# A change to a kernel

A Trainium2 kernel in raw Bass. Each change is traced through the code before it is run; then its result is given, and at the end why.

## The inputs

From the reference program:

~~~python
kernel_name = 'mk_perceiver_d2_seqx_r8_e2c65c'
~~~

The reference program's inputs, by name, type and shape:

~~~text
x: float32 [4, 128, 128]
ctx_1024: float32 [4, 2048, 128]
L0_xattn_Wq: float32 [128, 128]
L0_xattn_bq: float32 [128]
L0_xattn_Wk: float32 [128, 128]
L0_xattn_bk: float32 [128]
L0_xattn_Wv: float32 [128, 128]
L0_xattn_bv: float32 [128]
L0_xattn_Wo: float32 [128, 128]
L0_xattn_bo: float32 [128]
L0_attn_W_in: float32 [128, 512]
L0_attn_conv_w: float32 [256, 1, 4]
L0_attn_conv_b: float32 [256]
L0_attn_W_x: float32 [256, 40]
L0_attn_W_dt: float32 [8, 256]
L0_attn_b_dt: float32 [256]
L0_attn_A_log: float32 [256, 16]
L0_attn_D: float32 [256]
L0_attn_W_out: float32 [256, 128]
L0_ffn_w_gate: float32 [512, 128]
L0_ffn_w_up: float32 [512, 128]
L0_ffn_w_down: float32 [128, 512]
L1_xattn_Wg: float32 [128, 128]
L1_xattn_bg: float32 [128]
L1_xattn_Wo: float32 [128, 128]
L1_xattn_bo: float32 [128]
L1_attn_w_qkv: float32 [384, 128]
L1_attn_w_proj: float32 [128, 128]
L1_attn_b_proj: float32 [128]
L1_attn_rel_bias_table: float32 [32, 16]
L1_ffn_W1: float32 [512, 128]
L1_ffn_b1: float32 [512]
L1_ffn_W2: float32 [128, 512]
L1_ffn_b2: float32 [128]
~~~

## The kernel

This version passes the check below. Parts that the changes do not touch are left out, as marked.

~~~python
from contextlib import ExitStack
import concourse.bass as bass
from concourse import mybir
ALU = mybir.AluOpType
ACT = mybir.ActivationFunctionType
F32 = mybir.dt.float32
BF16 = mybir.dt.bfloat16
AX = mybir.AxisListType.X
P = 128
NB = 4
D = 128
T = NB * P
NH, HD = 16, 8
HG = 4
NG = NH // HG
KEYS = 2048
NC = KEYS // P
DH = 2
NS = 16
# ... lines 20 to 27 left out
HIGHEST = 3.4e38
ROUND = 12582912.0
INV255 = 1.0 / 255.0
INV127 = 1.0 / 127.0
BC = 2 * NS
DBC = 3 * BC + DTR
EARLY = [("x", T), ("ident", P), ("wqT", D), ("wkT", D), ("wvT", D)]
COLS = [("bq", 1), ("bk", 1), ("bv", 1), ("head_mask", HG), ("conv_b", DH), ("b_dt", DH), ("d_skip", DH),
        ("a_log", DH * NS), ("b1", IC), ("bg", 1), ("one_hot", BC), ("woT", D), ("head_rows", D)]
LATE = [("w_in", 4 * P), ("w_x", DH * DBC), ("w_dt", DH * P), ("w_out", DH * D), ("w_gateT", INNER),
# ... lines 38 to 51 stand in the diff
def places(fields):
    at, out = 0, {}
# ... lines 54 to 57 left out
def two_layers(nc, early, cols, late, rows, ctx_T, taps, ctx, out):
    st = ExitStack()
    with st:
        def sb(name, shape, dt=F32):
            return st.enter_context(nc.sbuf_tensor(name, shape, dt))
# ... lines 63 to 73 left out
        def C(name, i=0, n=1):
            return cols_sb[:, co[name][0] + i:co[name][0] + i + n]
        def L(name):
            return late_sb[:, la[name][0]:la[name][1]]
        def row(name):
            return rows_sb[:, ROWS.index(name), :]
        ident = E("ident")
        ctx_T_sb = sb("ctx_T_sb", [P, NB, NC, P])
        ctx_sb = sb("ctx_sb", [P, NB, NC, D])
        bias_vec = sb("bias_vec", [NH, 2 * P])
# ... lines 84 to 90 stand in the diff
        lnv = sb("lnv", [P, NB])
        rstd = sb("rstd", [P, NB])
        xn = sb("xn", [P, NB, D])
        xn_T = sb("xn_T", [P, T])
        ones = sb("ones", [P, P])
        eps_col = sb("eps_col", [P, 1])
        round_col = sb("round_col", [P, 1])
# ... lines 98 to 104 stand in the diff
        row_sum = sb("row_sum", [P, 2, NH])
        inv_sum = sb("inv_sum", [P, 2, NH])
        inv_T = sb("inv_T", [NH, P])
        o_T = sb("o_T", [P, P])
        attn_T = sb("attn_T", [P, 2, P])
        region = sb("region", [P, REGION])
        used = {}
        def turn(branch, shape, dt=F32, at=None):
            size = 1
            for n in shape:
                size *= n
            words = size if dt == F32 else size // 2
            at = used.get(branch, 0) if at is None else at
            used[branch] = at + words
            assert used[branch] <= REGION, (branch, used[branch])
            flat = region[:, at:at + words]
            if dt != F32:
                flat = flat.bitcast(dt)
            if len(shape) == 1:
                return flat
            names = "abcdef"[:len(shape)]
            return flat.rearrange(f"p ({' '.join(names)}) -> p {' '.join(names)}", **dict(zip(names, shape)))
        decay = turn("ssm", [NDA, T])
        wz = turn("heads", [2, HG, NG, HG, HD], at=used["ssm"])
        u = turn("ssm", [DH, T])
        gate = turn("ssm", [DH, T])
        bc_parts = sb("bc_parts", [3 * BC, T], BF16)
        delta = turn("ssm", [DH, T])
        du = turn("ssm", [DH, T])
        a_neg = sb("a_neg", [P, DH, NS])
# ... lines 135 to 142 left out
        c_sb = turn("ssm", [2, T])
        read = turn("ssm", [3, T])
        skip = turn("skip", [DH, P], at=loop_at + 12 * T)
        y2 = turn("ssm", [DH, T])
        w_red = sb("w_red", [P, 5])
# ... lines 148 to 154 stand in the diff
        w_pair = sb("w_pair", [2, 1])
        w_diag = sb("w_diag", [2, 2])
# ... lines 157 to 175 left out
        neg_biased = turn("self", [3, HG, P])
# ... lines 177 to 188 left out
        rel_bias = turn("gated", [NH, P])
# ... lines 190 to 196 left out
        h_T = turn("mlp", [IC, T])
        h_r1 = turn("mlp", [IC, T])
        h_r2 = turn("mlp", [IC, T])
# ... lines 200 to 218 stand in the diff
        S = {n: sem("s_" + n) for n in names}
        ctx_T_in = [sem(f"s_ctx_T_in{b}") for b in range(NB)]
        ctx_T_rest_in = sem("s_ctx_T_rest_in")
        ctx_in = [sem(f"s_ctx_in{b}") for b in range(NB)]
        def done(ins, name):
            return ins.then_inc(S[name], 1)
        block = st.enter_context(nc.Block())
        @block.sync
        def _(sp_):
            sp_.dma_start(early_sb[:, :], early).then_inc(S["early_in"], 16)
            for half, here in ((slice(0, NC // 2), ctx_T_in[0]), (slice(NC // 2, NC), ctx_T_rest_in)):
                sp_.dma_start(ctx_T_sb[:, 0, half, :], ctx_T[0][:, half, :]).then_inc(here, 16)
            sp_.dma_start(cols_sb[:, :], cols).then_inc(S["cols_in"], 16)
            for b in range(1, NB):
                sp_.dma_start(ctx_T_sb[:, b, :, :], ctx_T[b]).then_inc(ctx_T_in[b], 16)
            sp_.dma_start(rows_sb[:, :, :].rearrange("p r d -> p (r d)"),
                          rows.partition_broadcast(P)).then_inc(S["rows_in"], 16)
# ... lines 236 to 241 left out
            sp_.dma_start(skewed, bias_vec[:, None, 0:REL].to_broadcast([NH, P, REL])).then_inc(S["bias_out"], 16)
            sp_.wait_ge(S["bias_out"], 16)
            sp_.wait_ge(S["x_ready"], 3 * NB)
            by_query = bass.AP(bias_dram, P - 1, [[REL + 1, P], [P * (REL + 2), NH], [1, P]])
            sp_.dma_start(rel_bias[:, :, :], by_query).then_inc(S["bias_in"], 16)
            for b in range(NB):
                sp_.wait_ge(S["x_ready"], 5 * NB + b + 1)
                sp_.dma_start(out[b], X[6][:, b, :]).then_inc(S["stored"], 16)
            sp_.wait_ge(S["stored"], 16 * NB)
        @block.gpsimd
        def _(pool):
            steps = [0]
            def link(ins):
                done(ins, "pool_step")
                steps[0] += 1
                pool.wait_ge(S["pool_step"], steps[0])
            done(pool.memset(ones[:, :], 1.0), "ones_set")
            link(pool.memset(wz[:, :, :, :, :, :].rearrange("p i j g k d -> p (i j g k d)"), 0.0))
            pool.wait_ge(S["early_in"], 16)
            for i, name in enumerate(("wkT", "wvT")):
# ... lines 262 to 267 stand in the diff
            def add_bias(i, name):
                pool.wait_ge(S["rows_in"], 16)
                if i:
                    pool.wait_ge(S["x_ready"], NB * i)
                else:
                    pool.wait_ge(S["early_in"], 16)
                done(pool.tensor_tensor(xb[:, :, :], X[i], row(name)[:, None, :].to_broadcast([P, NB, D]), ALU.add),
                     "xb_ready")
# ... lines 276 to 281 stand in the diff
            def quantise_weight(i):
# ... lines 283 to 290 left out
            pool.wait_ge(S["delta"], DH)
            pool.wait_ge(S["u"], DH * len(SSM_GROUPS))
            done(pool.tensor_tensor(du[:, 1, :], delta[:, 1, :], u[:, 1, :], ALU.mult), "du_rest")
            for k in range(NS * DH):
                n = k // DH
                pool.wait_ge(S["state"], k + 1)
                pool.wait_ge(S["c_sb"], n + 1)
# ... lines 298 to 306 left out
        def _(act):
            steps = [0]
            def link(ins):
                done(ins, "act_step")
                steps[0] += 1
                act.wait_ge(S["act_step"], steps[0])
# ... lines 313 to 316 left out
            def copy_xn_T(n, b):
                act.wait_ge(S["xnT"], NB * n + b + 1)
                dst = xn_pad[:, b, CONV - 1:] if n == 1 else xn_T[:, b * P:b * P + P]
# ... lines 320 to 336 stand in the diff
                for hf in range(DH):
                    shared = conv_at[0][0] == conv_at[1][0]
                    act.wait_ge(S["conv_ps"], DH * i + (DH if shared else hf + 1))
                    at, col = conv_at[hf]
                    done(act.activation(u[:, hf, b0 * P:b1 * P], bank[at][:, col:col + n], ACT.Silu,
                                        bias=C("conv_b", hf)), "u")
            def gates(i):
# ... lines 344 to 346 left out
                done(act.activation(gate[:, :, b0 * P:b1 * P],
# ... lines 348 to 362 stand in the diff
                        act.wait_ge(S["neg_max"], w + 1)
                        if w >= 4:
# ... lines 365 to 381 stand in the diff
                        done(act.activation(o_T[:, :], bank[5][:, 0:P], ACT.Copy), "o_sb")
                    if due(t, RSTD) is not None:
# ... lines 384 to 393 stand in the diff
            act.wait_ge(S["early_in"], 16)
            act.wait_ge(S["eps_set"], 1)
            for b in range(NB):
                rsqrt_var(0, b)
# ... lines 398 to 404 stand in the diff
            a_rates = a_neg[:, :, :].rearrange("p a n -> p (a n)")
            link(act.activation(a_rates, C("a_log", 0, DH * NS), ACT.Exp))
# ... lines 407 to 420 left out
            for hf in range(DH):
                act.wait_ge(S["dt_ps"], hf + 1)
                done(act.activation(sp[:, hf, 0, :], bank[4 + hf][:, :], ACT.Abs, bias=C("b_dt", hf)), "sp_abs")
            for hf in range(DH):
                act.wait_ge(S["sp_abs"], hf + 1)
                link(act.activation(sp[:, hf, 2, :], sp[:, hf, 0, :], ACT.Exp, scale=-1.0))
                done(act.activation(sp[:, hf, 1, :], sp[:, hf, 2, :], ACT.Ln, bias=1.0), "sp_exp")
            def copy_c(n):
                act.wait_ge(S["c_ps"], n + 1)
# ... lines 430 to 432 left out
            act.wait_ge(S["a_neg"], 1)
            for k in range(NS * DH):
# ... lines 435 to 437 left out
                if n == 0:
                    act.wait_ge(S["delta"], hf + 1)
# ... lines 440 to 442 left out
                src = delta[:, hf, :].rearrange("p (b t) -> p b t", b=NB)[:, :, 1:]
# ... lines 444 to 449 left out
            for b in range(NB):
                act.wait_ge(S["q_mul"], b // 2 + 1)
                done(act.activation(q_rnd[:, b, :], xn[:, b, :], ACT.Identity, scale=q_mul[:, b:b + 1],
                                    bias=round_col[:, :]), "q_rnd")
# ... lines 454 to 528 left out
            for c in range(IC):
                act.wait_ge(S["hid_ps"], c + 1)
                done(act.activation(h_T[:, c, :], bank[c][:, :], ACT.Gelu, scale=zs[:, 0, 5:6],
                                    bias=C("b1", c)), "hid_sb")
# ... lines 533 to 537 left out
        def _(dve):
            steps = [0]
            def link(ins):
                done(ins, "dve_step")
                steps[0] += 1
                dve.wait_ge(S["dve_step"], steps[0])
# ... lines 544 to 549 left out
            def moments(i, b):
                if i:
                    dve.wait_ge(S["x_ready"], NB * (i - 1) + b + 1)
# ... lines 553 to 563 left out
            def place_values(b, src):
                src = src.rearrange("p (g j d) -> p g j d", g=NG, j=HG)
# ... lines 566 to 574 stand in the diff
                                       apply_absolute_value=True), "w_red")
            def weight_sums():
# ... lines 577 to 580 left out
                done(dve.tensor_scalar(w_diag[:, :], ident[0:2, 0:2], w_pair[:, 0:1], None, ALU.mult), "w_diag")
            def weight_inverses():
# ... lines 583 to 639 stand in the diff
                        dve.wait_ge(S["spread_ps"], v + 1)
                        if v >= 2:
                            dve.wait_ge(S["proj"], v - 1)
                        done(dve.tensor_tensor(attn_T[:, v % 2, :], o_T[:, :], bank[7][:, P:2 * P], ALU.mult), "attn")
                    if due(t, ADD) is not None:
# ... lines 645 to 654 stand in the diff
                            token_extremes(due(t, NORM))
                    if due(t, INVERSE) is not None:
                        v = ph * NB + due(t, INVERSE)
                        dve.wait_ge(S["probs"], 4 * v + 4)
# ... lines 659 to 661 left out
                    if due(t, INVERSE_T) is not None:
                        v = ph * NB + due(t, INVERSE_T)
                        dve.wait_ge(S["invT_ps"], v + 1)
# ... lines 665 to 672 stand in the diff
                        weight_sums()
                    if ph == 0 and t == WEIGHTS + 6:
# ... lines 675 to 689 left out
            def affine_bounds(i, w):
                z = zs[:, i, :]
                at = mark(dve.tensor_scalar(z[:, 7:8], rng[:, i, 1:2], z[:, 1:2], ROUND, ALU.mult, ALU.add))
                done(dve.tensor_tensor(z[:, 5:6], z[:, 0:1], w_scale[:, w:w + 1], ALU.mult), "z_out")
                after(at)
                link(dve.tensor_scalar(z[:, 2:3], z[:, 7:8], ROUND, ROUND + 255.0, ALU.max, ALU.min))
                link(dve.tensor_scalar(z[:, 3:4], z[:, 2:3], -1.0, 2.0 * ROUND, ALU.mult, ALU.add))
# ... lines 697 to 708 stand in the diff
                link(dve.tensor_tensor(bc_rest[0:end, :], rest[0:end, :], bc_parts[0:end, :], ALU.subtract))
                done(dve.tensor_copy(bc_parts[0:end, :], bc_rest[0:end, :]), "bc_parts")
                dve.wait_ge(S["bc_parts"], 1 if end > BC else 2)
            for hf in range(DH):
                dve.wait_ge(S["sp_abs"], hf + 1)
                ins = dve.tensor_scalar(du[:, hf, :], bank[4 + hf][:, :], C("b_dt", hf), 0.0, ALU.add, ALU.max)
            link(ins)
            def steps_of(hf):
                dve.wait_ge(S["sp_exp"], hf + 1)
                done(dve.tensor_tensor(delta[:, hf, :], du[:, hf, :], sp[:, hf, 1, :], ALU.add), "delta")
                dve.wait_ge(S["delta"], hf + 1)
                if hf == 0:
                    dve.wait_ge(S["u"], DH * (len(SSM_GROUPS) - 1) + 1)
                    done(dve.tensor_tensor(du[:, 0, :], delta[:, 0, :], u[:, 0, :], ALU.mult), "du")
            def drive(k):
                n, hf = k // DH, k % DH
                dve.wait_ge(S["b_ps"], n + 1)
# ... lines 726 to 730 left out
            dve.wait_ge(S["du"], 1)
            drive(0)
            for k in range(NS * DH):
                if k == 1:
                    dve.wait_ge(S["du_rest"], 1)
# ... lines 736 to 750 left out
                done(dve.tensor_tensor(X[2][:, b, :], bank[b][:, 0:P], X[1][:, b, :], ALU.add), "x_ready")
                moments(2, b)
            def token_steps(src, size, step, inv, mul, pair, ready, between=()):
                cols = slice(2 * pair, 2 * pair + 2)
                between = list(between) + [None] * 3
                at = mark(dve.tensor_reduce(size[:, cols], src[:, cols, :], AX, ALU.max, apply_absolute_value=True))
# ... lines 757 to 759 left out
                at = mark(dve.tensor_scalar(step[:, cols], size[:, cols], 1e-5, None, ALU.max))
# ... lines 761 to 763 left out
                at = mark(dve.reciprocal(inv[:, cols], step[:, cols]))
# ... lines 765 to 775 left out
            dve.wait_ge(S["w_scaled"], 1)
# ... lines 777 to 815 left out
            def finish_gated(b):
# ... lines 817 to 820 left out
                dve.wait_ge(S["xb_ready"], 2)
# ... lines 822 to 829 left out
            for b in range(NB):
# ... lines 831 to 843 left out
                if b >= 1:
# ... lines 845 to 851 stand in the diff
            range_of_all(0)
# ... lines 853 to 881 left out
            at = clip(order[0])
            for i in range(IC):
# ... lines 884 to 886 left out
                at = following
            dve.wait_ge(S["xb_ready"], 4)
# ... lines 889 to 894 left out
        def _(pe):
            def mm(dst, lhsT, rhs, start=True, stop=True):
                return pe.matmul(dst, lhsT, rhs, start=start, stop=stop)
            def turn_xn(i, n, b):
                pe.wait_ge(S["xn"], NB * i + b + 1)
# ... lines 900 to 909 stand in the diff
                done(pe.transpose(turned_xn(n, b), xn[:, b, :], ident), "xnT")
# ... lines 911 to 932 stand in the diff
                mm(bank[6][:, 0:3], ones[:, :], w_red[:, 0:3])
                pe.transpose(bank[6][0:2, P:2 * P], w_red[:, 3:5], ident)
# ... lines 935 to 938 left out
            def channels(i, part):
                b0, b1, conv_at, (gate_bank, at) = SSM_GROUPS[i]
                n = (b1 - b0) * P
                pe.wait_ge(S["xnT_sb"], NB + b1)
# ... lines 943 to 950 left out
                for j in range(CONV):
# ... lines 952 to 995 stand in the diff
                        pe.wait_ge(S["inv_sum"], v + 1)
                        if b >= 1:
# ... lines 998 to 1014 stand in the diff
                                         v_heads[:, b, j, g].rearrange("p k d -> p (k d)"),
                                         probs_T[:, (4 * v + g) % (2 * NG), j, :], j == 0, j == HG - 1)
# ... lines 1017 to 1037 stand in the diff
                        spread_maxima()
            pe.wait_ge(S["ones_set"], 1)
# ... lines 1040 to 1052 stand in the diff
                channels(2, part)
            for i, (b0, b1, _, _) in enumerate(SSM_GROUPS):
                cols = slice(b0 * P, b1 * P)
# ... lines 1056 to 1060 left out
            pe.wait_ge(S["dt_sb"], 1)
# ... lines 1062 to 1064 left out
            pe.wait_ge(S["bc_parts"], 2)
            pe.wait_ge(S["consts"], 2)
            def spread(n):
# ... lines 1068 to 1073 left out
                if n >= 1:
                    pe.wait_ge(S["c_sb"], n)
# ... lines 1076 to 1079 left out
            pe.wait_ge(S["skip"], DH)
# ... lines 1081 to 1117 left out
            def down(b):
                pe.wait_ge(S["w_quant"], 3)
                pe.wait_ge(S["hqT_sb"], b + 1)
                if b >= 2:
                    pe.wait_ge(S["x_ready"], 2 * NB + b - 1)
# ... lines 1123 to 1145 left out
            def gated_queries(b):
                pe.wait_ge(S["xnT_sb"], 2 * NB + b + 1)
# ... lines 1148 to 1165 left out
            def project_mix(b):
                pe.wait_ge(S["mix_sb"], b + 1)
                if b >= 1:
                    pe.wait_ge(S["x_ready"], 3 * NB + b)
# ... lines 1170 to 1175 left out
            pe.wait_ge(S["x_ready"], 2 * NB + 3)
# ... lines 1177 to 1181 left out
            pe.wait_ge(S["xnT_sb"], 3 * NB)
# ... lines 1183 to 1203 left out
                mix(b, 2)
                mix(b, 3)
# ... lines 1206 to 1212 stand in the diff
                done(pe.transpose(bank[7][0:2 * IC, 384:512], ext[:, i, :, :].rearrange("p m c -> p (m c)"), ident),
                     "ext_ps")
# ... lines 1215 to 1246 left out
def packed(inputs):
    import numpy as np
    a = {k: np.asarray(v) for k, v in inputs.items()}
    def rows_of(m, at=0):
# ... lines 1251 to 1257 left out
    head_mask = np.zeros((P, HG), np.float32)
# ... lines 1259 to 1270 left out
    cols = {"bq": col(a["L0_xattn_bq"]), "bk": col(a["L0_xattn_bk"]), "bv": col(a["L0_xattn_bv"]), "head_mask": head_mask,
            "conv_b": col(a["L0_attn_conv_b"]),
            "b_dt": col(a["L0_attn_b_dt"]), "d_skip": col(a["L0_attn_D"]), "a_log": by_chunk(a["L0_attn_A_log"]),
            "b1": col(a["L1_ffn_b1"]), "bg": col(a["L1_xattn_bg"]), "one_hot": one_hot,
            "woT": a["L0_xattn_Wo"].T, "head_rows": head_rows}
# ... lines 1276 to 1280 left out
    rows = [a[n] for n in ("L0_xattn_bo", "L1_xattn_bo", "L1_attn_b_proj", "L1_ffn_b2")]
# ... lines 1282 to 1301 left out
~~~

## The check

Each version is built for the chip and then run in the instruction-level simulator with its race detector on. The run must end, and the outputs must be finite and agree with the reference within bounds. A version can fail by a data race, a semaphore race, a deadlock, NaN or inf, wrong values, a read of memory that it has not written, or a refusal by the build. The simulator fills memory that was never written with NaN and refuses most reads of bytes that still belong to an earlier tile.

## Change 1, to the kernel above

~~~diff
--- before.py
+++ after.py
@@ -38,14 +38,18 @@
         ("w_upT", INNER), ("w_downT", INNER), ("w1T", INNER), ("w2T", INNER), ("wgT", D), ("wo1", D),
         ("wqkvT", 3 * D), ("w_projT", D), ("bias_table", NH), ("bias_hot", 2 * P)]
 ROWS = ["bo0", "bo1", "b_proj", "b2"]
-LAG = 2
-INVERSE, INVERSE_T, VALUES, SCALE, PROJECT, ADD, RSTD, NORM, TURN = 6, 7, 8, 9, 10, 11, 11, 12, 13
+INVERSE, INVERSE_T, VALUES, HEADS_OUT, SCALE, PROJECT, ADD, RSTD, NORM = 4, 5, 5, 6, 7, 7, 8, 8, 9
+STEPS = 23
 def due(t, stage):
     b = (t - stage) // NG
     return b if (t - stage) % NG == 0 and 0 <= b < NB else None
-WEIGHTS = 9
-LAST_TURN, LAST_QK = 2, 6
-CHANNELS = {17: [(0, 0)], 18: [(0, 1)], 23: [(0, "gates"), (1, "gates")], 25: [(1, 0), (1, 1)]}
+def ahead(t, phase):
+    b = (t - phase) // NG + 1
+    return b if (t - phase) % NG == 0 and 0 < b < NB else None
+WEIGHTS = 6
+LAST_TURN, LAST_QK = 2, 3
+TURNS = {13: 0, 15: 1, 18: 2, 22: 3}
+CHANNELS = {16: [(0, 0), (0, 1)], 17: [(0, "gates")], 19: [(1, 0), (1, 1), (1, "gates")]}
 FILLS = {"early_in": 20, "bc_parts": 16, "hidden": 12, "hidden_rest": 12, "swiglu_out": 4}
 SSM_GROUPS = [(0, 2, [(0, 0), (0, 2 * P)], (1, 0)), (2, 3, [(2, 0), (2, P)], (2, 2 * P)),
               (3, 4, [(3, 0), (5, 0)], (4, 0))]
@@ -84,7 +88,8 @@
         REL = 2 * P - 1
         bias_dram = nc.dram_tensor("bias_scratch", (NH, P * (REL + 2)), F32)
         X = [E("x").rearrange("p (b d) -> p b d", b=NB)]
-        X += [sb(f"x{i}", [P, NB, D])[:, :, :] for i in range(1, 7)]
+        X += [sb(f"x{i}", [P, NB, D])[:, :, :] for i in range(1, 3)]
+        X = [X[i % 3] for i in range(7)]
         xb = sb("xb", [P, NB, D])
         stats = sb("stats", [P, NB, 6])
         mv = sb("mv", [P, NB, 2])
@@ -98,7 +103,9 @@
         ident_b = sb("ident_b", [P, P], BF16)
         one_hot_b = sb("one_hot_b", [P, BC], BF16)
         v_T = sb("v_T", [P, P])
-        k_groups = sb("k_groups", [P, NG, T])
+        k_exp = sb("k_exp", [P, NB, HG, P])
+        bk_heads = sb("bk_heads", [P, HG])
+        wkz = sb("wkz", [P, HG, NG, HG, HD])
         v_heads = sb("v_heads", [P, NB, HG, NG, HG, HD])
         neg_max = sb("neg_max", [P, 4, HG])
         probs = sb("probs", [P, 4, HG, P])
@@ -148,7 +155,7 @@
         w_scale = sb("w_scale", [P, 5])
         w_inv = sb("w_inv", [P, 5])
         w_tmp = sb("w_tmp", [P, INNER])
-        q_heads = turn("heads", [HG, T], at=8960)
+        q_sb = turn("heads", [T], at=8960)
         probs_T = turn("heads", [2 * NG, HG, P])
         w_names = ["w_gateT", "w_upT", "w_downT", "w1T", "w2T"]
         wq = [sb(f"wq_{n}", [P, INNER], BF16) for n in w_names]
@@ -200,19 +207,21 @@
         h_q = turn("mlp", [IC, T], BF16)
         bank = [st.enter_context(nc.psum_tensor(f"bank{i}", [P, 512], F32)) for i in range(8)]
         def turned_xn(n, b):
-            at = bank[[7 - b % 2 * 4, 6 if b else 7, 5 + b % 2, 7 if b == 3 else b][n]]
+            at = bank[[7 - b % 2 * 4, 6, 5 + b % 2, 7 if b == 3 else b][n]]
             return at[:, 3 * P:4 * P] if n == 1 else at[:, b * P:b * P + P]
         def turned_xq(b):
             return bank[0 if b % 2 else 7][:, 0:P // 2].bitcast(BF16)
-        def kv_bank(v, i):
-            return bank[4 if v == 0 and i == 1 else 6]
+        def vT_at(v):
+            return bank[5 if v else 4][:, P:2 * P]
+        def v_tok_at(v):
+            return bank[5 if v else 4][:, 2 * P:3 * P]
         def turned_xq8(half):
             return bank[6 + half][:, 0:P].bitcast(BF16)
         names = """taps_in early_in cols_in late_in rows_in bias_out bias_in stored consts ones_set eps_set act_step dve_step
             pool_step w_red w_diag w_all w_scaled w_quant bias_vec bias_sb ln_mv ln_rstd xn xnT xnT_sb x_ready
-            xb_ready q_ps q_heads wz kv_ps k_sb vT_sb v_tok_ps v_ps v_sb scores neg_max probs probs_T_ps
+            xb_ready q_ps q_sb wz wkz k_ps bk_heads k_sb vT_ps vT_sb v_tok_ps v_ps v_sb scores neg_max probs probs_T_ps
             probs_T_sb pv inv_sum invT_ps invT_sb spread_ps o_sb attn proj gates_ps conv_ps w_tap u gate_sb dbc_ps
-            bc_hi bc_parts dt_sb dt_ps sp_abs sp_exp delta du du_rest skip a_neg pads k_pads b_ps c_ps c_sb
+            bc_hi bc_parts dt_sb dt_ps sp_abs sp_exp delta du du_rest skip a_neg pads b_ps c_ps c_sb
             decay drive state read y y2 out_ps q_mul q_rnd h_mul h_rnd xq q_gate xqT xqT_sb gate_ps up_ps silu
             hid hq hqT hqT_sb down g_ps g_sb g_scores c_gate_ps c_gate row_max shift p2 p2T p2T_sb mix mix_sb
             fin ext ext_ps ext_diag rng z_inv z_out xq8 xq8T xq8T_sb hid_ps hid_sb h_round h_q down8""".split()
@@ -262,6 +271,7 @@
                 for j in range(HG):
                     done(pool.tensor_copy(wz[:, i, j, :, j, :],
                                           E(name).rearrange("p (g k d) -> p g k d", g=NG, k=HG)[:, :, j, :]), "wz")
+            link(pool.memset(wkz[:, :, :, :, :].rearrange("p j g k d -> p (j g k d)"), 0.0))
             done(pool.memset(v_heads[:, :, :, :, :, :].rearrange("p b j g k d -> p (b j g k d)"), 0.0), "pads")
             done(pool.memset(xn_pad[:, :, 0:CONV - 1], 0.0), "pads")
             done(pool.memset(decay[:, :, 0:T:P], 0.0), "pads")
@@ -276,6 +286,10 @@
             add_bias(0, "bo0")
             pool.wait_ge(S["late_in"], 16)
             pool.wait_ge(S["taps_in"], 16)
+            for j in range(HG):
+                done(pool.tensor_copy(wkz[:, j, :, j, :],
+                                      L("wqkvT")[:, D:2 * D].rearrange("p (g k d) -> p g k d", g=NG, k=HG)[:, :, j, :]),
+                     "wkz")
             for j in range(CONV):
                 done(pool.tensor_tensor(w_tap[:, j, :], L("w_in")[:, 0:DH * P], w_tap[:, j, :], ALU.mult), "w_tap")
             pool.wait_ge(S["w_scaled"], 1)
@@ -320,17 +334,9 @@
                 if n == 1:
                     act.wait_ge(S["pads"], 2)
                 done(act.activation(dst, turned_xn(n, b), ACT.Copy), "xnT_sb")
-            def keys(v):
-                act.wait_ge(S["kv_ps"], 2 * v + 2 if v else 1)
-                act.wait_ge(S["k_pads"], 1)
-                for g in range(NG):
-                    rows = slice(32 * g, 32 * g + 32)
-                    ins = act.activation(k_groups[rows, g, v * P:v * P + P], bank[6][rows, 0:P], ACT.Identity,
-                                         bias=C("bk")[rows, :])
-                done(ins, "k_sb")
             def values(v):
-                act.wait_ge(S["kv_ps"], 2 * v + 2)
-                done(act.activation(v_T[:, :], kv_bank(v, 1)[:, P:2 * P], ACT.Identity, bias=C("bv")), "vT_sb")
+                act.wait_ge(S["vT_ps"], v + 1)
+                done(act.activation(v_T[:, :], vT_at(v), ACT.Identity, bias=C("bv")), "vT_sb")
             def channel_inputs(i):
                 b0, b1, conv_at, _ = SSM_GROUPS[i]
                 n = (b1 - b0) * P
@@ -348,15 +354,18 @@
                                     bank[gate_bank][:, at:at + DH * n].rearrange("p (h t) -> p h t", h=DH),
                                     ACT.Silu), "gate_sb")
             def self_keys(b):
-                act.wait_ge(S["kv_ps"], 2 * NB + 1 + b // (NB - 1))
-                for g in range(NG):
-                    rows = slice(32 * g, 32 * g + 32)
-                    ins = act.activation(k_groups[rows, g, b * P:b * P + P], bank[6][rows, b * P:b * P + P], ACT.Copy)
-                done(ins, "k_sb")
+                act.wait_ge(S["k_ps"], NB + b + 1)
+                done(act.activation(k_exp[:, b, :, :].rearrange("p j k -> p (j k)"), bank[6][:, :], ACT.Copy), "k_sb")
+            def turned_probs(w):
+                act.wait_ge(S["probs_T_ps"], w + 1)
+                if w // NG >= 2:
+                    act.wait_ge(S["pv"], w // NG - 1)
+                done(act.activation(probs_T[:, w % (2 * NG)].rearrange("p h k -> p (h k)"), bank[4][:, :], ACT.Copy),
+                     "probs_T_sb")
             def attention(ph):
-                for t in range(NG * (NB - 1) + TURN + 1):
-                    if ph == 0 and t % NG == 2 and t // NG + 1 < NB:
-                        keys(t // NG + 1)
+                for t in range(STEPS):
+                    if ph == 1 and ahead(t, 1) is not None:
+                        self_keys(ahead(t, 1))
                     if t < 4 * NB:
                         w = ph * 16 + t
                         v, g = w // NG, t % NG
@@ -365,17 +374,19 @@
                             act.wait_ge(S["probs_T_ps"], w - 3)
                         if g == 0 and v >= 2:
                             act.wait_ge(S["inv_sum"], v - 1)
-                        src = bank[t % 3][:, :].rearrange("p (h k) -> p h k", h=HG) if ph == 0 else neg_biased[:, t % 3]
+                        src = bank[t % 4][:, :].rearrange("p (h k) -> p h k", h=HG) if ph == 0 else neg_biased[:, t % 3]
                         for j in range(HG):
                             h = HG * g + j
                             ins = act.activation(probs[:, w % 4, j, :], src[:, j, :], ACT.Exp,
                                                  bias=neg_max[:, w % 4, j:j + 1], scale=1.0 if ph == 0 else -1.0,
                                                  accum_out=row_sum[:, v % 2, h:h + 1])
                         done(ins, "probs")
-                    if ph == 0 and t % NG == 2 and t // NG + 1 < NB:
-                        values(t // NG + 1)
-                    if due(t, VALUES) is not None:
-                        v = ph * NB + due(t, VALUES)
+                    if 0 <= t - 1 < 4 * NB and (t - 1) % 2:
+                        turned_probs(ph * 16 + t - 1)
+                    if ph == 0 and ahead(t, 2) is not None:
+                        values(ahead(t, 2))
+                    if due(t, HEADS_OUT) is not None:
+                        v = ph * NB + due(t, HEADS_OUT)
                         act.wait_ge(S["pv"], v + 1)
                         if v >= 1:
                             act.wait_ge(S["attn"], v)
@@ -384,10 +395,8 @@
                         rsqrt_var(1 if ph == 0 else 5, due(t, RSTD))
                         if ph == 0 and due(t, RSTD) == NB - 1:
                             act.preload_act_table_set("silu_and_others")
-                    if ph == 0 and due(t, TURN) is not None:
-                        copy_xn_T(1, due(t, TURN))
-                    if ph == 1 and t in (1, 4, LAST_QK + 1):
-                        self_keys((1, 4, LAST_QK + 1).index(t) + 1)
+                    if ph == 0 and t in TURNS:
+                        copy_xn_T(1, TURNS[t])
                     if ph == 1 and t == LAST_TURN:
                         copy_xn_T(3, NB - 1)
             act.preload_act_table_set("natural_log_exp_and_others")
@@ -398,7 +407,6 @@
             for b in range(NB):
                 copy_xn_T(0, b)
             act.wait_ge(S["cols_in"], 16)
-            keys(0)
             values(0)
             done(act.activation(one_hot_b[:, :], C("one_hot", 0, BC), ACT.Copy), "consts")
             done(act.activation(ident_b[:, :], ident, ACT.Copy), "consts")
@@ -566,9 +574,13 @@
                 for j in range(HG):
                     ins = dve.tensor_copy(v_heads[:, b, j, :, j, :], src[:, :, j, :])
                 return ins
-            def keys_values(v):
+            def keys(v):
+                dve.wait_ge(S["k_ps"], v + 1)
+                done(dve.tensor_tensor(k_exp[:, v, :, :], bank[6][:, :].rearrange("p (j k) -> p j k", j=HG),
+                                       bk_heads[:, :, None].to_broadcast([P, HG, P]), ALU.add), "k_sb")
+            def token_values(v):
                 dve.wait_ge(S["v_tok_ps"], v + 1)
-                done(place_values(v, bank[6][:, 2 * P:3 * P]), "v_sb")
+                done(place_values(v, v_tok_at(v)), "v_sb")
             def reduce_weight(i):
                 dve.wait_ge(S["late_in"], 16)
                 done(dve.tensor_reduce(w_red[:, i:i + 1], L(w_names[i]), AX, ALU.add if i < 3 else ALU.max,
@@ -583,57 +595,57 @@
                 dve.wait_ge(S["w_all"], 1)
                 link(dve.tensor_scalar(w_scale[:, 3:5], bank[6][:, 8:10], INV127, 1e-8, ALU.mult, ALU.max))
                 done(dve.reciprocal(w_inv[:, :], w_scale[:, :]), "w_scaled")
-            def queries(ph, b):
-                dve.wait_ge(S["q_ps"], 1 if ph == 0 else 2 + b // (NB - 1))
-                dve.wait_ge(S["cols_in"], 16)
-                cols = slice(b * P, b * P + P)
-                for j in range(HG):
-                    if ph == 0:
-                        ins = dve.tensor_scalar(q_heads[:, j, cols], bank[5][:, cols], C("bq"), C("head_mask", j),
-                                                ALU.add, ALU.mult)
-                    else:
-                        ins = dve.tensor_scalar(q_heads[:, j, cols], bank[5][:, cols], C("head_mask", j), None,
-                                                ALU.mult)
-                done(ins, "q_heads")
+            def queries(ph, b0, b1):
+                dve.wait_ge(S["q_ps"], 1 if ph == 0 else 2 + b0 // (NB - 1))
+                cols = slice(b0 * P, b1 * P)
+                if ph == 0:
+                    dve.wait_ge(S["cols_in"], 16)
+                    done(dve.tensor_scalar(q_sb[:, cols], bank[5][:, cols], C("bq"), HD ** -0.5, ALU.add, ALU.mult),
+                         "q_sb")
+                else:
+                    done(dve.tensor_scalar(q_sb[:, cols], bank[5][:, cols], HD ** -0.5, None, ALU.mult), "q_sb")
             def token_extremes(b):
                 dve.wait_ge(S["xn"], 5 * NB + b + 1)
                 dve.tensor_reduce(ext[:, 0, 0, b:b + 1], xn[:, b, :], AX, ALU.max)
                 done(dve.tensor_reduce(ext[:, 0, 1, b:b + 1], xn[:, b, :], AX, ALU.min, negate=True), "ext")
+            def maxima(ph, t):
+                w = ph * 16 + t
+                g = t % NG
+                dve.wait_ge(S["scores"], w + 1)
+                src = bank[t % 4][:, :].rearrange("p (h k) -> p h k", h=HG)
+                if ph == 0:
+                    if w >= 4:
+                        dve.wait_ge(S["probs"], w - 3)
+                    done(dve.tensor_reduce(neg_max[:, w % 4, :], src, AX, ALU.max, negate=True), "neg_max")
+                else:
+                    dve.wait_ge(S["bias_in"], 16)
+                    dve.wait_ge(S["probs"], w - 2)
+                    for j in range(HG):
+                        ins = dve.tensor_tensor_reduce(neg_biased[:, t % 3, j, :], src[:, j, :],
+                                                       rel_bias[:, HG * g + j, :], -1.0, HIGHEST,
+                                                       ALU.add, ALU.min, neg_max[:, w % 4, j:j + 1])
+                    done(ins, "neg_max")
             def attention(ph):
                 i_out = 1 if ph == 0 else 5
-                for t in range(NG * (NB - 1) + TURN + 1):
-                    if t < 4 * NB:
-                        w = ph * 16 + t
-                        b, g = t // NG, t % NG
-                        dve.wait_ge(S["scores"], w + 1)
-                        src = bank[t % 3][:, :].rearrange("p (h k) -> p h k", h=HG)
-                        if ph == 0:
-                            if w >= 4:
-                                dve.wait_ge(S["probs"], w - 3)
-                            done(dve.tensor_reduce(neg_max[:, w % 4, :], src, AX, ALU.max, negate=True), "neg_max")
-                        else:
-                            dve.wait_ge(S["bias_in"], 16)
-                            dve.wait_ge(S["probs"], w - 2)
-                            for j in range(HG):
-                                ins = dve.tensor_tensor_reduce(neg_biased[:, t % 3, j, :], src[:, j, :],
-                                                               rel_bias[:, HG * g + j, :], -1.0, HIGHEST,
-                                                               ALU.add, ALU.min, neg_max[:, w % 4, j:j + 1])
-                            done(ins, "neg_max")
-                    query_steps = (1, 2, 3) if ph == 0 else (1, 3, LAST_QK + 1)
-                    if t in query_steps:
-                        queries(ph, query_steps.index(t) + 1)
-                    if ph == 1 and t in (LAST_TURN + 2, LAST_TURN + 3):
-                        dve.wait_ge(S["v_ps"], 1)
-                        for b in range(2):
-                            b += 2 * (t - LAST_TURN - 2)
-                            done(place_values(b, bank[7][:, b * P:b * P + P]), "v_sb")
-                    if 0 <= t - LAG < 4 * NB:
-                        w = ph * 16 + t - LAG
+                maxima(ph, 0)
+                for t in range(STEPS):
+                    if ph == 0 and ahead(t, 1) is not None:
+                        keys(ahead(t, 1))
+                    if t + 1 < 4 * NB:
+                        maxima(ph, t + 1)
+                    if 0 <= t - 1 < 4 * NB and (t - 1) % 2 == 0:
+                        w = ph * 16 + t - 1
                         dve.wait_ge(S["probs_T_ps"], w + 1)
                         if w // NG >= 2:
                             dve.wait_ge(S["pv"], w // NG - 1)
-                        done(dve.tensor_copy(probs_T[:, w % (2 * NG)].rearrange("p h k -> p (h k)"),
-                                             bank[3 + w % 2][:, :]), "probs_T_sb")
+                        done(dve.tensor_copy(probs_T[:, w % (2 * NG)].rearrange("p h k -> p (h k)"), bank[4][:, :]),
+                             "probs_T_sb")
+                    if ph == 1 and t == LAST_QK:
+                        queries(1, NB - 1, NB)
+                    if ph == 1 and t in (0, 1, 2, LAST_QK + 1):
+                        b = min(t, NB - 1)
+                        dve.wait_ge(S["v_ps"], 1 + b // (NB - 1))
+                        done(place_values(b, bank[7][:, b * P:b * P + P]), "v_sb")
                     if due(t, SCALE) is not None:
                         v = ph * NB + due(t, SCALE)
                         dve.wait_ge(S["o_sb"], v + 1)
@@ -645,10 +657,14 @@
                         b = due(t, ADD)
                         v = ph * NB + b
                         dve.wait_ge(S["proj"], v + 1)
+                        if ph == 0 and b + 2 < NB:
+                            dve.wait_ge(S["v_tok_ps"], b + 3)
                         dve.wait_ge(S["xb_ready"], 1 if ph == 0 else 3)
-                        done(dve.tensor_tensor(X[i_out][:, b, :], bank[5][:, 2 * P:3 * P], xb[:, b, :], ALU.add),
+                        done(dve.tensor_tensor(X[i_out][:, b, :], bank[5][:, 3 * P:4 * P], xb[:, b, :], ALU.add),
                              "x_ready")
                         moments(i_out, b)
+                    if ph == 0 and ahead(t, 4) is not None:
+                        token_values(ahead(t, 4))
                     if due(t, NORM) is not None:
                         normed(i_out, due(t, NORM))
                         if ph == 1:
@@ -665,8 +681,6 @@
                         if v >= 1:
                             dve.wait_ge(S["spread_ps"], v)
                         done(dve.tensor_copy(inv_T[:, :], bank[7][0:NH, 0:P]), "invT_sb")
-                    if ph == 0 and t % NG == 3 and t // NG + 1 < NB:
-                        keys_values(t // NG + 1)
                     if ph == 0 and WEIGHTS <= t < WEIGHTS + 5:
                         reduce_weight(t - WEIGHTS)
                     if ph == 0 and t == WEIGHTS + 5:
@@ -697,12 +711,15 @@
                 link(dve.tensor_scalar(z[:, 4:5], z[:, 3:4], 255.0, None, ALU.add))
             done(dve.memset(eps_col[:, :], EPS), "eps_set")
             link(dve.memset(round_col[:, :], ROUND))
-            done(dve.memset(k_groups[:, :, :].rearrange("p g k -> p (g k)"), 0.0), "k_pads")
             dve.wait_ge(S["early_in"], 16)
             layer_norm(0)
-            queries(0, 0)
+            dve.wait_ge(S["cols_in"], 16)
+            done(dve.tensor_scalar(bk_heads[:, :], C("head_mask", 0, HG), 0.0, C("bk"), ALU.is_gt, ALU.mult), "bk_heads")
+            dve.wait_ge(S["bk_heads"], 1)
+            keys(0)
+            queries(0, 0, NB)
             dve.wait_ge(S["pads"], 1)
-            keys_values(0)
+            token_values(0)
             attention(0)
             dve.wait_ge(S["bc_hi"], 1)
             for rest, end in ((bank[6], 2 * BC), (bc_rest, BC)):
@@ -845,7 +862,7 @@
                     normed(4, b - 1)
             finish_gated(NB - 1)
             moments(4, NB - 1)
-            queries(1, 0)
+            queries(1, 0, NB - 1)
             normed(4, NB - 1)
             attention(1)
             dve.wait_ge(S["xn"], 6 * NB)
@@ -900,10 +917,8 @@
                 if n == 3:
                     pe.wait_ge(S["p2"] if b < 3 else S["x_ready"], 4 * NB)
                 elif n == 1:
-                    if b == 0:
-                        pe.wait_ge(S["attn"], 2)
-                    else:
-                        pe.wait_ge(S["w_scaled"], 1)
+                    pe.wait_ge(S["w_scaled"], 1)
+                    if b:
                         pe.wait_ge(S["xnT_sb"], NB * n + b)
                 elif b >= 2:
                     pe.wait_ge(S["xnT_sb"], NB * n + b - 1)
@@ -911,22 +926,36 @@
             def keep_warm(n, at):
                 for _ in range(n):
                     mm(bank[at][:, 0:2 * P], ones[:, :].bitcast(BF16)[:, 0:P], ones[:, :].bitcast(BF16))
-            def keys_values(v, i):
+            def context_chunk(v, j):
+                pe.wait_ge(ctx_T_rest_in if v == 0 and j >= HG // 2 else ctx_T_in[v], 16)
+            def keys(v):
                 if v >= 1:
+                    pe.wait_ge(S["k_sb"], v)
+                for j in range(HG):
+                    context_chunk(v, j)
+                    for g in range(NG):
+                        ins = mm(bank[6][32 * g:32 * g + 32, j * P:j * P + P],
+                                 wz[:, 0, j, g].rearrange("p k d -> p (k d)"), ctx_T_sb[:, v, NG * j + g, :])
+                done(ins, "k_ps")
+            def values(v):
+                if v >= 1:
+                    pe.wait_ge(S["q_sb"], 1)
                     pe.wait_ge(S["v_sb"], v)
+                if v >= 3:
+                    pe.wait_ge(S["x_ready"], v - 2)
                 for j in range(HG):
-                    pe.wait_ge(ctx_T_rest_in if v == 0 and j >= HG // 2 else ctx_T_in[v], 16)
+                    context_chunk(v, j)
                     for g in range(NG):
-                        ins = mm(kv_bank(v, i)[32 * g:32 * g + 32, i * P:i * P + P],
-                                 wz[:, i, j, g].rearrange("p k d -> p (k d)"),
+                        ins = mm(vT_at(v)[32 * g:32 * g + 32, :], wz[:, 1, j, g].rearrange("p k d -> p (k d)"),
                                  ctx_T_sb[:, v, NG * j + g, :], j == 0, j == HG - 1)
-                done(ins, "kv_ps")
+                done(ins, "vT_ps")
             def turn_values(v):
-                pe.wait_ge(S["k_sb"], v + 1)
                 pe.wait_ge(S["vT_sb"], v + 1)
-                done(pe.transpose(bank[6][:, 2 * P:3 * P], v_T[:, :], ident), "v_tok_ps")
+                if v >= 2:
+                    pe.wait_ge(S["o_sb"], v - 1)
+                done(pe.transpose(v_tok_at(v), v_T[:, :], ident), "v_tok_ps")
             def weight_sums():
-                pe.wait_ge(S["v_sb"], NB)
+                pe.wait_ge(S["k_sb"], NB)
                 pe.wait_ge(S["late_in"], 16)
                 pe.wait_ge(S["ones_set"], 1)
                 pe.wait_ge(S["w_red"], 5)
@@ -952,44 +981,50 @@
                     ins = mm(bank[conv_bank][:, col:col + n], w_tap[:, j, part * P:part * P + P],
                              xn_pad[:, b0:b1, j:j + P], j == 0, j == CONV - 1)
                 done(ins, "conv_ps")
-            def self_queries_keys(b0, b1):
+            def self_queries(b0, b1):
                 cols = slice(b0 * P, b1 * P)
                 pe.wait_ge(S["xnT_sb"], 3 * NB + b1)
                 if b0:
-                    pe.wait_ge(S["q_heads"], NB + b0)
-                    pe.wait_ge(S["k_sb"], NB + b0)
+                    pe.wait_ge(S["q_sb"], 2)
                 done(mm(bank[5][:, cols], L("wqkvT")[:, 0:D], xn_T[:, cols]), "q_ps")
-                done(mm(bank[6][:, cols], L("wqkvT")[:, D:2 * D], xn_T[:, cols]), "kv_ps")
-            def self_values():
-                pe.wait_ge(S["xnT_sb"], 4 * NB)
-                for b in range(NB):
+            def self_keys(b):
+                pe.wait_ge(S["xnT_sb"], 3 * NB + b + 1)
+                pe.wait_ge(S["wkz"], HG)
+                if b:
+                    pe.wait_ge(S["k_sb"], NB + b)
+                for j in range(HG):
+                    ins = mm(bank[6][:, j * P:j * P + P], wkz[:, j].rearrange("p g k d -> p (g k d)"),
+                             xn_T[:, b * P:b * P + P])
+                done(ins, "k_ps")
+            def self_values(b0, b1):
+                pe.wait_ge(S["xnT_sb"], 3 * NB + b1)
+                pe.wait_ge(S["x_ready"], 4 * NB)
+                if b0:
+                    pe.wait_ge(S["v_sb"], NB + b0)
+                for b in range(b0, b1):
                     ins = mm(bank[7][:, b * P:b * P + P], xn_T[:, b * P:b * P + P], L("wqkvT")[:, 2 * D:3 * D])
                 done(ins, "v_ps")
+            def score(ph, t):
+                b, g = t // NG, t % NG
+                rows = slice(32 * g, 32 * g + 32)
+                pe.wait_ge(S["k_sb"], ph * NB + b + 1)
+                pe.wait_ge(S["q_sb"], 1 if ph == 0 else 2 + b // (NB - 1))
+                if t >= 4:
+                    pe.wait_ge(S["probs" if ph == 0 else "neg_max"], ph * 16 + t - 3)
+                done(mm(bank[t % 4][:, :], q_sb[rows, b * P:b * P + P],
+                        k_exp[rows, b, :, :].rearrange("p j k -> p (j k)")), "scores")
             def attention(ph):
                 w_o = C("woT", 0, D) if ph == 0 else L("w_projT")
-                for t in range(NG * (NB - 1) + TURN + 1):
-                    if t < 4 * NB:
-                        b, g = t // NG, t % NG
-                        pe.wait_ge(S["k_sb"], ph * NB + b + 1)
-                        pe.wait_ge(S["q_heads"], ph * NB + b + 1)
-                        if t >= 3:
-                            pe.wait_ge(S["probs" if ph == 0 else "neg_max"], ph * 16 + t - 2)
-                        for j in range(HG):
-                            ins = mm(bank[t % 3][:, j * P:j * P + P],
-                                     q_heads[:, j, b * P:b * P + P], k_groups[:, g, b * P:b * P + P])
-                        done(ins, "scores")
-                    if ph == 0 and t % NG < 2 and t // NG + 1 < NB:
-                        keys_values(t // NG + 1, t % NG)
-                    if 0 <= t - LAG < 4 * NB:
-                        w = ph * 16 + t - LAG
-                        pe.wait_ge(S["probs"], w + 1)
-                        if w >= 2:
-                            pe.wait_ge(S["probs_T_sb"], w - 1)
-                        for j in range(HG):
-                            ins = pe.transpose(bank[3 + w % 2][:, j * P:j * P + P], probs[:, w % 4, j, :], ident)
-                        done(ins, "probs_T_ps")
-                    if ph == 0 and t % NG == 3 and t // NG + 1 < NB:
-                        turn_values(t // NG + 1)
+                score(ph, 0)
+                score(ph, 1)
+                for t in range(STEPS):
+                    if t % 2 == 0 and t + 2 < 4 * NB:
+                        score(ph, t + 2)
+                        score(ph, t + 3)
+                    if ahead(t, 0) is not None:
+                        (keys if ph == 0 else self_keys)(ahead(t, 0))
+                    if ph == 0 and ahead(t, 1) is not None:
+                        values(ahead(t, 1))
                     if due(t, INVERSE_T) is not None:
                         b = due(t, INVERSE_T)
                         v = ph * NB + b
@@ -998,17 +1033,27 @@
                             pe.wait_ge(S["attn"], v)
                         elif ph == 1:
                             pe.wait_ge(S["v_sb"], 2 * NB)
-                        if ph == 0 and b >= 2:
-                            pe.wait_ge(S["xnT_sb"], NB + 1)
                         done(pe.transpose(bank[7][0:NH, 0:P], inv_sum[:, v % 2, :], ident), "invT_ps")
+                    if 0 <= t - 1 < 4 * NB:
+                        w = ph * 16 + t - 1
+                        pe.wait_ge(S["probs"], w + 1)
+                        if w >= 1:
+                            pe.wait_ge(S["probs_T_sb"], w)
+                        if w == 0:
+                            pe.wait_ge(S["v_sb"], 1)
+                        for j in range(HG):
+                            ins = pe.transpose(bank[4][:, j * P:j * P + P], probs[:, w % 4, j, :], ident)
+                        done(ins, "probs_T_ps")
                     if due(t, VALUES) is not None:
                         b = due(t, VALUES)
                         v = ph * NB + b
                         pe.wait_ge(S["probs_T_sb"], 4 * v + 4)
                         pe.wait_ge(S["v_sb"], v + 1)
-                        pe.wait_ge(S["q_heads"], (ph + 1) * NB)
+                        pe.wait_ge(S["q_sb"], 1 + 2 * ph)
                         if b >= 1:
                             pe.wait_ge(S["x_ready"], (0 if ph == 0 else 4 * NB) + b)
+                        if ph == 0 and b + 2 <= NB:
+                            pe.wait_ge(S["v_sb"], min(b + 2, NB))
                         for j in range(HG):
                             for g in range(NG):
                                 ins = mm(bank[5][32 * g:32 * g + 32, 0:P],
@@ -1017,21 +1062,24 @@
                         done(ins, "pv")
                         pe.wait_ge(S["invT_sb"], v + 1)
                         done(mm(bank[7][:, P:2 * P], C("head_rows", 0, D)[0:NH, :], inv_T[:, :]), "spread_ps")
-                    if ph == 0 and due(t, TURN) is not None:
-                        turn_xn(1, 1, due(t, TURN))
+                    if ph == 0 and t in TURNS:
+                        turn_xn(1, 1, TURNS[t])
                     if ph == 0:
                         for group, part in CHANNELS.get(t, ()):
                             channels(group, part)
                     if ph == 1 and t == LAST_TURN:
                         turn_xn(4, 3, NB - 1)
                     if ph == 1 and t == LAST_QK:
-                        self_queries_keys(NB - 1, NB)
-                    if ph == 1 and t == LAST_TURN + 1:
-                        self_values()
+                        self_queries(NB - 1, NB)
+                        self_values(NB - 1, NB)
                     if due(t, PROJECT) is not None:
                         v = ph * NB + due(t, PROJECT)
                         pe.wait_ge(S["attn"], v + 1)
-                        done(mm(bank[5][:, 2 * P:3 * P], attn_T[:, v % 2, :], w_o), "proj")
+                        if ph == 0 and v + 2 < NB:
+                            pe.wait_ge(S["vT_sb"], v + 3)
+                        done(mm(bank[5][:, 3 * P:4 * P], attn_T[:, v % 2, :], w_o), "proj")
+                    if ph == 0 and ahead(t, 3) is not None:
+                        turn_values(ahead(t, 3))
                     if ph == 0 and t == WEIGHTS + 5:
                         weight_sums()
                     if ph == 0 and t == WEIGHTS + 6:
@@ -1040,13 +1088,13 @@
             keep_warm(FILLS["early_in"], 7)
             pe.wait_ge(S["early_in"], 16)
             pe.wait_ge(S["wz"], HG)
-            keys_values(0, 0)
+            keys(0)
             for b in range(NB):
                 turn_xn(0, 0, b)
             pe.wait_ge(S["xnT_sb"], NB)
             done(mm(bank[5][:, :], E("wqT"), xn_T[:, :]), "q_ps")
             pe.wait_ge(S["wz"], 2 * HG)
-            keys_values(0, 1)
+            values(0)
             turn_values(0)
             attention(0)
             for part in (0, 1, "gates"):
@@ -1206,7 +1254,9 @@
             for b in range(NB - 1):
                 turn_xn(4, 3, b)
             project_mix(NB - 1)
-            self_queries_keys(0, NB - 1)
+            self_queries(0, NB - 1)
+            self_keys(0)
+            self_values(0, NB - 1)
             attention(1)
             def extremes(i):
                 pe.wait_ge(S["ext"], NB + i)
~~~

### Trace

1. Hunks in order.
- Constants: new stage offsets, STEPS = 23, `ahead`, TURNS, CHANNELS.
- X becomes three buffers indexed i % 3.
- k_groups gives way to k_exp, bk_heads and wkz; q_heads to q_sb at 8960, so probs_T moves down.
- `turned_xn` n == 1 always uses bank 6; vT and v_tok go to bank 4 (v = 0) or bank 5. Semaphore names change.
- Pool: wkz memset and four copies.
- ACT: `self_keys` copies a whole bank 6; `turned_probs` takes odd w; `values` moves.
- DVE: `keys`, `token_values`, one-op `queries`, `maxima` one step ahead, even w for probs_T, v placement at t = 0, 1, 2, 4 of phase 1.
- PE: `keys`, `values`, `self_keys`, split `self_values`, `score` with K = 32, new waits in `attention`.
- PE before attention(1): `self_queries(0, 3)`, `self_keys(0)`, `self_values(0, 3)`.

2. Space and overlap. k_groups and k_exp are both 8 KiB. wkz adds 2 KiB, bk_heads 16 B, and four X buffers of 2 KiB go, so SBUF shrinks. In `region`, the old q_heads and probs_T covered words 8960 to 15104; the new pair covers 8960 to 13568, a subset. probs_T outlives the old q_heads there, but ACT passes `pv` 4 at t = 18 before leaving attention(0), so later ACT writes follow the last read.

3. X aliasing. X[3] overwrites X[0]. Its last other-engine reader is `add_bias(0)`, and DVE waited `xb_ready` 1 for X[1]. X[4] overwrites X[1], whose Pool reader is covered by `dve.wait_ge(S["xb_ready"], 2)`. Closed for the printed lines.

4. Key mathematics. wz[:, 0, j, g] holds only head j of group g, with zeros elsewhere. Each j now writes its own 128 columns of bank 6 with start and stop true, so nothing accumulates. bk_heads is (mask > 0) * bk, zero outside head j. A score takes rows 32g to 32g+32 of q_sb against 512 columns: one bank, row start 0/32/64/96. Could two row tiles meet in one bank? The bank is t % 4 and g is t % 4, so each row tile keeps its own bank. wkz is memset under `link`, then copied after `late_in`, and PE waits `wkz` 4. bk_heads is waited before `keys(0)`. The query factor HD ** -0.5 replaces the one in head_mask, whose fill is left out.

5. probs_T_sb now has two incrementing engines. Transpose w waits `probs_T_sb` w, and copy w waits `probs_T_ps` w + 1, so each increment follows the previous one. Values 1 (DVE), 2 (ACT), 3 (DVE) come in fixed order. No semaphore race.

6. Bank 5 in phase 0. PE t = 1 writes vT(1), ACT reads it at t = 2, PE t = 3 writes v_tok(1), DVE reads it at t = 4 and raises `v_sb` to 2. PE t = 5 issues vT(2) after `v_sb` 2, then pv(0). Can ACT read vT(2) while pv(0) writes bank 5? At t = 6 ACT first runs `turned_probs(5)`, waiting `probs_T_ps` 6, issued on PE after pv(0); the Trainium skill's TensorE page states that matmuls start and complete in program order. So the read is later. PROJECT(0) at t = 7 waits `vT_sb` 3 and `attn` 1. ADD(0) waits `v_tok_ps` 3, covering the v_tok(2) write. PE t = 9 waits `v_sb` 3 and `x_ready` 1. At t = 13, pv(2) waits `v_sb` 4. Closed through the last trip at t = 17.

7. Banks 4, 6 and 7 in phase 0. Transpose w = 0 waits `v_sb` 1, closing DVE's read of bank 4. The weight sums at t = 11 wait `k_sb` 4, and the turns into bank 6 wait `w_scaled`. Group 1 now writes convolution before gates in bank 2, but no ACT read of it is printed inside attention(0). The ACT loop ends with `copy_xn_T(1, 3)` at t = 22, behind the PE turn at t = 22, hence after the gates of t = 19. The call sites of the later reads are left out.

8. Deadlock. Phase 0: DVE `keys(1)` at t = 1 needs PE t = 0; score 4 at PE t = 2 needs that k_sb. VALUES(0) needs `invT_sb` 1 from DVE t = 5, whose inputs are issued earlier on PE in t = 5. Phase 1: `self_values(3, 4)` at t = 3 needs `v_sb` 7 from DVE t = 2; DVE at t = 3 needs `q_ps` 3, issued just before. `v_sb` 8 comes at DVE t = 4, before PE's inverse transpose at t = 5. No cycle.

9. Bank 7 at the start of phase 1. `self_values(0, NB - 1)` now runs before attention(1), fills bank 7 columns 0 to 384 and raises `v_ps` to 1. DVE reads them by `place_values(b, bank[7][:, b * P:b * P + P])` at t = 0, 1, 2. Who else touches bank 7 then? `turned_xn(3, 3)` selects `7 if b == 3`, columns 3P to 4P, so PE at t = LAST_TURN = 2 transposes into bank 7. Its waits are `xn` 20 and, by the n == 3 branch, `x_ready` 16. Both are met before DVE enters attention(1).

10. Do other waits order it? Before the turn at t = 2, PE passes score 4 and 5 (`neg_max` 17 and 18, from `maxima` 0 and 1, before DVE's t = 0 placement), then transpose w = 17 (`probs` 18, `probs_T_sb` 17). DVE raises `probs_T_sb` to 17 at t = 1, before its four copies for b = 1; those for b = 2 come at t = 2. Nothing waits for `v_sb` 6 or 7: that wait sits in `self_values(3, 4)` at t = 3, and the `v_sb` 8 wait at t = 5. The PE write and the DVE reads of bank 7 are therefore unordered, in the same quadrants.

11. Disjoint columns do not help. The Trainium skill's PSUM page says a TensorE write and a VectorE read on one bank and quadrant collide whatever the columns, and asks for a guard by bank. ACT's `copy_xn_T(3, NB - 1)` at t = 2 also reads bank 7, guarded by `xnT` alone, so it can meet DVE's b = 2 reads. The former order, turn first and then `self_values` behind `xnT_sb` 4 * NB, had excluded both.

12. Weighing. Spaces, arithmetic, semaphore counts and progress hold where printed. The fault is bank 7 in phase 1: the turned block of b = 3 is written while DVE may still place v for b = 1 and 2, with the release at `probs_T_sb` 17 putting them close in time. The forecast is a PSUM bank conflict reported as a data race.

Verdict before the run: it fails with a data race (chance of passing: 13 in 100).

### Result

The version failed with a data race.

~~~text
PsumBankConflict: PSUM bank conflict (core 0): PE WRITE(bank7) and the earlier DVE READ(bank7) both use PSUM bank 7, partitions 0-31, and nothing orders them: the earlier instruction is DVE instruction #352 and engine PE is only synchronized with DVE instructions through #336.
Prior Instruction I-1757 : DVE TensorCopy out=[dt.float32@v_heads_set+1432:[[2048, 128], [32, 4], [1, 8]]] in=[dt.float32@bank7_set+280:[[512, 128], [32, 4], [1, 8]]]  update:S[s_v_sb]++1
Current Instruction I-3207 :  PE Matmult wait:S[s_x_ready]>=16 out=[dt.float32@bank7_set+384:[[512, 128], [1, 128]]] in=[dt.float32@early_sb_set+512:[[1024, 128], [1, 128]], dt.float32@xn_set+384:[[512, 128], [1, 128]]] start_tensor_calc=True stop_tensor_calc=True is_transpose=True tile_size=(128, 128) tile_position=(0, 0)  update:S[s_xnT]++1
~~~

## Trying a fix

Steps 9 and 10 found it: I-3207 is the b = 3 turn at LAST_TURN, behind `x_ready` 16 alone; I-1757 reads bank7+280, the b = 2, j = 3 piece. A repair can order the turn after `v_sb` 7; waiting there also covers ACT's read.

~~~diff
--- before.py
+++ after.py
@@ -1069,4 +1069,5 @@
                             channels(group, part)
                     if ph == 1 and t == LAST_TURN:
+                        pe.wait_ge(S["v_sb"], 2 * NB - 1)
                         turn_xn(4, 3, NB - 1)
                     if ph == 1 and t == LAST_QK:
~~~

`v_sb` reaches 7 with the b = 2 placement at DVE t = 2. That needs `scores` 20, issued by PE at t = 0, and `probs_T_ps` 17 from t = 1, so the wait closes no cycle. The last value block is written behind `xnT_sb` 16, hence after ACT's read. The count 8 comes only later. The remaining risk is a second fault in later steps of phase 1 or in left-out readers of the banks. Chance of passing: 84 in 100.

The patched version passed the check.

The run confirms that ordering the turn behind `v_sb` 7 removes the report and closes no cycle; the patched version was not run on a chip. It cures the fault and gives up the turn's overlap with the b = 1 and 2 placements. "`x_ready` 16 alone" is false: `turn_xn` also waits `xn` 20. The same wait could stand in the n == 3 branch of `turn_xn`, for b = 3.

## Why change 1 failed

The deciding rule, in the message, is that two engines' uses of one PSUM bank and quadrant need something that orders them; by the Trainium skill's PSUM page that holds even at disjoint columns. Before the change, program order on PE and the wait of `self_values()` for `xnT_sb` 16 kept every value read behind the turn and its copy.

By that page, overlap on a chip raises a collision error and can corrupt the read. No run shows the overlap.

The trace in hindsight. The forecast was right, and steps 9 and 10 decided it. Step 11's second overlap, ACT's `copy_xn_T(3, NB - 1)` against the b = 2 reads, was not reported; the patched version excludes it, because that copy waits for a turn that now follows `v_sb` 7. Steps 3 and 7 rest partly on left-out lines; step 3 names a Pool reader of X[1], but no printed Pool call reads X[1]. The failing run itself settles the bank 7 pair. The later pass leaves the unchanged parts of steps 2 to 8 without a simulator objection.

To carry over. When a matmul into a PSUM bank is moved ahead of another writer of that bank, check that every other engine's read of that bank in the same quadrants is ordered before or after the later write, even at other columns. When a wait is added for those reads, recheck the waits for cycles.
